# Recurrent phase: progress tracked per sequence, token admission by count, larger token and `z` pools, reordered weight quantisation

A Trainium2 kernel in Tile, reviewed for correctness before it was run.

## The reference

~~~python
import numpy as np
import jax
import jax.numpy as jnp
def _softmax(x, axis=-1):
    return jax.nn.softmax(x, axis=axis)
def _gelu(x):
    return jax.nn.gelu(x, approximate=True)
def _silu(x):
    return jax.nn.silu(x)
def _sigmoid(x):
    return jax.nn.sigmoid(x)
def _layernorm(x, axis=-1, eps=1e-05):
    m = jnp.mean(x, axis=axis, keepdims=True)
    v = jnp.var(x, axis=axis, keepdims=True)
    return (x - m) / jnp.sqrt(v + eps)
def _scatter_add(tgt, idx, src, axis=0):
    return tgt.at[idx].add(src)
def _segment_sum(src, seg, n):
    return jax.ops.segment_sum(src, seg, n)
kernel_name = 'mk_pixart_resid_d1_seqx_r2_48d257'
def setup_inputs(seed: int=0):
    np.random.seed(seed)
    _w = jnp.asarray
    def _rec_inputs():
        import jax
        import jax.numpy as jnp
        _rk = jax.random.key(seed)
        x = 7.22e-05 + 1 * jax.random.normal(jax.random.fold_in(_rk, 1), (8, 512, 512), jnp.float32)
        _lenS = 512 - jax.random.randint(jax.random.fold_in(_rk, 7), (8,), 0, max(1, 512 // 4) + 1, jnp.int32)
        _lenS2 = 512 - jax.random.randint(jax.random.fold_in(_rk, 8), (8,), 0, max(1, 512 // 4) + 1, jnp.int32)
        _ctx_1024P = jax.random.normal(jax.random.fold_in(_rk, 11), (8, 16, 512), jnp.float32)
        _ctx_1024c = jax.random.dirichlet(jax.random.fold_in(_rk, 511), 0.3 * jnp.ones((16,), jnp.float32), (8, 512))
        _ctx_1024t = jnp.einsum('bsk,bkd->bsd', _ctx_1024c, _ctx_1024P)
        _ctx_1024t = _ctx_1024t * jax.lax.rsqrt(jnp.mean(jnp.square(_ctx_1024t)) + 1e-12) * 0.953939
        ctx_1024 = 5.54337e-07 + 0.0180436 * (_ctx_1024t + 0.3 * jax.random.normal(jax.random.fold_in(_rk, 611), (8, 512, 512), jnp.float32))
        cond_1024 = 0.000192168 + 0.0182672 * jax.random.normal(jax.random.fold_in(_rk, 12), (8, 512), jnp.float32)
        return (x, ctx_1024, cond_1024)
    x, ctx_1024, cond_1024 = _rec_inputs()
    def _L0_xcond_setup():
        import jax, jax.numpy as jnp
        import numpy as np
        B, S, H, L = (4, 1024, 512, 4)
        CLAMP_LO, CLAMP_HI = (1e-08, 1.0 - 1e-08)
        LN_EPS = 1e-05
        def _linear_scan(a, b):
            def combine(left, right):
                al, bl = left
                ar, br = right
                return (ar * al, ar * bl + br)
            _, h = jax.lax.associative_scan(combine, (a, b), axis=1)
            return h
        def _mingru(x, Wz, bz, Wh, bh):
            z = jax.nn.sigmoid(jnp.einsum('bsi,hi->bsh', x, Wz) + bz)
            h_tilde = jnp.tanh(jnp.einsum('bsi,hi->bsh', x, Wh) + bh)
            a = jnp.clip(1.0 - z, CLAMP_LO, CLAMP_HI)
            return _linear_scan(a, z * h_tilde)
        def _layernorm(x, gamma, beta):
            mu = jnp.mean(x, axis=-1, keepdims=True)
            var = jnp.mean(jnp.square(x - mu), axis=-1, keepdims=True)
            return (x - mu) * jax.lax.rsqrt(var + LN_EPS) * gamma + beta
        def _stack(x, Wz, bz, Wh, bh, gamma, beta):
            h = x
            for i in range(L):
                h_new = _mingru(h, Wz[i], bz[i], Wh[i], bh[i])
                if i > 0:
                    h_new = h_new + h
                h = _layernorm(h_new, gamma, beta)
            return h
        key = jax.random.key(seed)
        ks = jax.random.split(key, 13)
        s = 1.0 / np.sqrt(H)
        u = lambda k, shape: jax.random.uniform(k, shape, jnp.float32, -s, s)
        return {'x': jax.random.normal(ks[0], (B, S, H), jnp.float32), 'fwd_Wz': u(ks[1], (L, H, H)), 'fwd_bz': u(ks[2], (L, H)), 'fwd_Wh': u(ks[3], (L, H, H)), 'fwd_bh': u(ks[4], (L, H)), 'bwd_Wz': u(ks[5], (L, H, H)), 'bwd_bz': u(ks[6], (L, H)), 'bwd_Wh': u(ks[7], (L, H, H)), 'bwd_bh': u(ks[8], (L, H)), 'fusion_W': u(ks[9], (H, 2 * H)), 'fusion_b': u(ks[10], (H,)), 'ln_gamma': jnp.ones((H,), jnp.float32), 'ln_beta': jnp.zeros((H,), jnp.float32)}
    _L0_xcond_all = _L0_xcond_setup()
    _L0_xcond_in = {k: v for k, v in _L0_xcond_all.items() if k in ('fusion_W', 'fusion_b', 'ln_gamma', 'ln_beta')}
    del _L0_xcond_all
    def _L0_ffn_setup():
        import jax, jax.numpy as jnp
        import numpy as np
        EPS = 1e-06
        LN_EPS = 1e-05
        def _absmean_core(W):
            gamma = jnp.mean(jnp.abs(W)) + EPS
            Ws = W / gamma
            Wq = jnp.sign(Ws) * jnp.minimum(jnp.round(jnp.abs(Ws)), 1.0)
            return (Wq, gamma)
        @jax.custom_vjp
        def absmean(W):
            return _absmean_core(W)[0]
        def _absmean_fwd(W):
            Wq, gamma = _absmean_core(W)
            return (Wq, gamma)
        def _absmean_bwd(gamma, g):
            return (g / gamma,)
        absmean.defvjp(_absmean_fwd, _absmean_bwd)
        def layernorm(x, w, b, eps=LN_EPS):
            mu = jnp.mean(x, axis=-1, keepdims=True)
            var = jnp.mean((x - mu) ** 2, axis=-1, keepdims=True)
            return (x - mu) * jax.lax.rsqrt(var + eps) * w + b
        key = jax.random.key(seed)
        k1, k2, k3 = jax.random.split(key, 3)
        d, h = (512, 2048)
        B, T = (8, 1024)
        return {'x': jax.random.normal(k1, (B, T, d), jnp.float32), 'W_fc': jax.random.normal(k2, (h, d), jnp.float32), 'ln_w': jnp.ones((h,), jnp.float32), 'ln_b': jnp.zeros((h,), jnp.float32), 'W_proj': jax.random.normal(k3, (d, h), jnp.float32)}
    _L0_ffn_all = _L0_ffn_setup()
    _L0_ffn_in = {k: v for k, v in _L0_ffn_all.items() if k in ('W_fc', 'ln_w', 'ln_b', 'W_proj')}
    del _L0_ffn_all
    return {'x': x, 'ctx_1024': ctx_1024, 'cond_1024': cond_1024, 'L0_xcond_fusion_W': _L0_xcond_in['fusion_W'], 'L0_xcond_fusion_b': _L0_xcond_in['fusion_b'], 'L0_xcond_ln_gamma': _L0_xcond_in['ln_gamma'], 'L0_xcond_ln_beta': _L0_xcond_in['ln_beta'], 'L0_ffn_W_fc': _L0_ffn_in['W_fc'], 'L0_ffn_ln_w': _L0_ffn_in['ln_w'], 'L0_ffn_ln_b': _L0_ffn_in['ln_b'], 'L0_ffn_W_proj': _L0_ffn_in['W_proj']}
def reference(x, ctx_1024, cond_1024, L0_xcond_fusion_W, L0_xcond_fusion_b, L0_xcond_ln_gamma, L0_xcond_ln_beta, L0_ffn_W_fc, L0_ffn_ln_w, L0_ffn_ln_b, L0_ffn_W_proj):
    import jax
    import jax.numpy as jnp
    def _L0_xcond_ref(x, fwd_Wz, fwd_bz, fwd_Wh, fwd_bh, bwd_Wz, bwd_bz, bwd_Wh, bwd_bh, fusion_W, fusion_b, ln_gamma, ln_beta):
        import jax, jax.numpy as jnp
        import numpy as np
        B, S, H, L = (4, 1024, 512, 4)
        CLAMP_LO, CLAMP_HI = (1e-08, 1.0 - 1e-08)
        LN_EPS = 1e-05
        def _linear_scan(a, b):
            def combine(left, right):
                al, bl = left
                ar, br = right
                return (ar * al, ar * bl + br)
            _, h = jax.lax.associative_scan(combine, (a, b), axis=1)
            return h
        def _mingru(x, Wz, bz, Wh, bh):
            z = jax.nn.sigmoid(jnp.einsum('bsi,hi->bsh', x, Wz) + bz)
            h_tilde = jnp.tanh(jnp.einsum('bsi,hi->bsh', x, Wh) + bh)
            a = jnp.clip(1.0 - z, CLAMP_LO, CLAMP_HI)
            return _linear_scan(a, z * h_tilde)
        def _layernorm(x, gamma, beta):
            mu = jnp.mean(x, axis=-1, keepdims=True)
            var = jnp.mean(jnp.square(x - mu), axis=-1, keepdims=True)
            return (x - mu) * jax.lax.rsqrt(var + LN_EPS) * gamma + beta
        def _stack(x, Wz, bz, Wh, bh, gamma, beta):
            h = x
            for i in range(L):
                h_new = _mingru(h, Wz[i], bz[i], Wh[i], bh[i])
                if i > 0:
                    h_new = h_new + h
                h = _layernorm(h_new, gamma, beta)
            return h
        h_fwd = _stack(x, fwd_Wz, fwd_bz, fwd_Wh, fwd_bh, ln_gamma, ln_beta)
        h_bwd = _stack(jnp.flip(x, axis=1), bwd_Wz, bwd_bz, bwd_Wh, bwd_bh, ln_gamma, ln_beta)
        h_bwd = jnp.flip(h_bwd, axis=1)
        h_comb = jnp.concatenate([h_fwd, h_bwd], axis=-1)
        return jnp.einsum('bsi,hi->bsh', h_comb, fusion_W) + fusion_b
    def _L0_ffn_ref(x, W_fc, ln_w, ln_b, W_proj):
        import jax, jax.numpy as jnp
        import numpy as np
        EPS = 1e-06
        LN_EPS = 1e-05
        def _absmean_core(W):
            gamma = jnp.mean(jnp.abs(W)) + EPS
            Ws = W / gamma
            Wq = jnp.sign(Ws) * jnp.minimum(jnp.round(jnp.abs(Ws)), 1.0)
            return (Wq, gamma)
        @jax.custom_vjp
        def absmean(W):
            return _absmean_core(W)[0]
        def _absmean_fwd(W):
            Wq, gamma = _absmean_core(W)
            return (Wq, gamma)
        def _absmean_bwd(gamma, g):
            return (g / gamma,)
        absmean.defvjp(_absmean_fwd, _absmean_bwd)
        def layernorm(x, w, b, eps=LN_EPS):
            mu = jnp.mean(x, axis=-1, keepdims=True)
            var = jnp.mean((x - mu) ** 2, axis=-1, keepdims=True)
            return (x - mu) * jax.lax.rsqrt(var + eps) * w + b
        h = jnp.einsum('btd,hd->bth', x, absmean(W_fc))
        h = jax.nn.gelu(h, approximate=False)
        h = layernorm(h, ln_w, ln_b)
        return jnp.einsum('bth,dh->btd', h, absmean(W_proj))
    x = x + _L0_xcond_ref(_layernorm(x, axis=-1), ctx_1024, cond_1024, ctx_1024, cond_1024, ctx_1024, cond_1024, ctx_1024, cond_1024, L0_xcond_fusion_W, L0_xcond_fusion_b, L0_xcond_ln_gamma, L0_xcond_ln_beta)
    x = x + _L0_ffn_ref(_layernorm(x, axis=-1), L0_ffn_W_fc, L0_ffn_ln_w, L0_ffn_ln_b, L0_ffn_W_proj)
    return x
_drawn_inputs = setup_inputs
def setup_inputs(seed=0):
    import zlib
    import numpy as np
    out = dict(_drawn_inputs(seed))
    spreads = {'L0_xcond_ln_gamma': (1.0, 0.2),
     'L0_xcond_ln_beta': (0.0, 0.1),
     'L0_ffn_ln_w': (1.0, 0.2),
     'L0_ffn_ln_b': (0.0, 0.1)}
    factors = {}
    for name, (base, spread) in spreads.items():
        noise = np.random.default_rng([zlib.crc32(name.encode()), seed]).standard_normal(out[name].shape)
        drawn = base * np.exp(spread * noise) if base else spread * noise
        out[name] = jnp.asarray(drawn.astype(out[name].dtype))
    for name, factor in factors.items():
        out[name] = (out[name] * factor).astype(out[name].dtype)
    return out
~~~

## The kernel before

This version passed the check below.

~~~python
from contextlib import ExitStack
import concourse.bass as bass
import concourse.tile as tile
from concourse import mybir
from concourse.bass import ts
from concourse.masks import make_identity
from concourse._compat import with_exitstack
F32 = mybir.dt.float32
F32R = mybir.dt.float32r
AF = mybir.ActivationFunctionType
ALU = mybir.AluOpType
AX = mybir.AxisListType
PSUM = bass.MemoryType.PSUM
P = 128
LN_EPS = 1e-5
Q_EPS = 1e-6
CLAMP_LO = 1e-8
CLAMP_HI = 1.0 - 1e-8
@with_exitstack
def kernel_body(
    ctx: ExitStack,
    tc: tile.TileContext,
    x: bass.AP,
    gru_wT: bass.AP,
    gru_b: bass.AP,
    fus_wT: bass.AP,
    fus_b: bass.AP,
    gamma: bass.AP,
    beta: bass.AP,
    fc_wT: bass.AP,
    ffn_ln_w: bass.AP,
    ffn_ln_b: bass.AP,
    proj_wT: bass.AP,
    out: bass.AP,
):
    nc = tc.nc
    B, S, H = x.shape
    L = gru_wT.shape[0]
    F = fc_wT.shape[1]
    NC_ = H // P
    NT = S // P
    NF = F // P
    NQ = F // 512
    NP_ = NF // NC_
    const = ctx.enter_context(tc.tile_pool(name="const", bufs=1))
    small = ctx.enter_context(tc.tile_pool(name="small", bufs=8))
    wpool = ctx.enter_context(tc.tile_pool(name="wts", bufs=1))
    hp = ctx.enter_context(tc.tile_pool(name="h", bufs=6))
    dram = ctx.enter_context(tc.tile_pool(name="x1", bufs=1, space=bass.MemoryType.DRAM))
    rec = ExitStack()
    ctx.push(rec)
    fusp = rec.enter_context(tc.tile_pool(name="fus", bufs=1))
    tokp = rec.enter_context(tc.tile_pool(name="tok", bufs=11))
    xsp = rec.enter_context(tc.tile_pool(name="xs", bufs=9))
    stgp = rec.enter_context(tc.tile_pool(name="stg", bufs=4))
    x1 = [[dram.tile([P, H], F32, tag=f"x1_{b}_{t}", name=f"x1_{b}_{t}") for t in range(NT)] for b in range(B)]
    gw = [wpool.tile([P, NC_, H], F32, tag=f"w{l}", name=f"gw{l}") for l in range(L)]
    xs = {}
    def load_x(use, b, t):
        xs[use, b, t] = xsp.tile([P, H], F32, tag="xs", name=f"x{use}_{b}_{t}")
        nc.sync.dma_start(out=xs[use, b, t], in_=x[b, ts(t, P), :])
    def load_gw(l):
        nc.scalar.dma_start(out=gw[l], in_=gru_wT[l].rearrange("(c p) h -> p c h", p=P))
    gb = const.tile([P, L, NC_], F32, name="gb")
    gam = const.tile([P, NC_], F32, name="gam")
    bet = const.tile([P, NC_], F32, name="bet")
    fb = const.tile([P, H], F32, name="fb")
    lnw = const.tile([P, NF], F32, name="lnw")
    lnb = const.tile([P, NF], F32, name="lnb")
    for t in range(NT):
        load_x("n", 0, t)
    load_gw(0)
    nc.scalar.dma_start(out=gb, in_=gru_b)
    nc.scalar.dma_start(out=gam, in_=gamma)
    nc.scalar.dma_start(out=bet, in_=beta)
    for t in range(NT):
        load_x("n", 1, t)
    fw = fusp.tile([P, 2 * NC_, H], F32, name="fw")
    nc.scalar.dma_start(out=fb, in_=fus_b.broadcast_to([P, H]))
    nc.scalar.dma_start(out=fw, in_=fus_wT.rearrange("(c p) h -> p c h", p=P))
    for l in range(1, L):
        load_gw(l)
    nc.scalar.dma_start(out=lnw, in_=ffn_ln_w)
    nc.scalar.dma_start(out=lnb, in_=ffn_ln_b)
    ident = const.tile([P, P], F32, name="ident")
    make_identity(nc, ident)
    ones = const.tile([P, P], F32, name="ones")
    nc.vector.memset(ones, 1.0)
    mhalf = const.tile([P, 1], F32, name="mhalf")
    nc.vector.memset(mhalf, -0.5)
    ngb = const.tile([P, L, NC_], F32, name="ngb")
    def stats(parts, name, rs=None):
        st = small.tile([P, NQ, 6], F32, tag="st", name=f"st_{name}")
        for i, p in enumerate(parts):
            nc.vector.bn_stats(st[:, i, :], p)
        mv = small.tile([P, 2], F32, tag="mv", name=f"mv_{name}")
        nc.vector.bn_aggr(mv, st[:, : len(parts), :].rearrange("p n s -> p (n s)"))
        ve = small.tile([P, 1], F32, tag="ve", name=f"ve_{name}")
        nc.vector.tensor_scalar(ve, mv[:, 1:2], LN_EPS, None, ALU.add)
        if rs is None:
            rs = small.tile([P, 1], F32, tag="rs", name=f"rs_{name}")
        nc.gpsimd.tensor_tensor(rs, ve, mhalf, ALU.pow)
        return mv[:, 0:1], rs
    def normalise(dst, src, mu_rs):
        nc.vector.tensor_scalar(dst, src, mu_rs[0], mu_rs[1], ALU.subtract, ALU.mult)
    def ternary(dst, w, hi_lo):
        nc.vector.tensor_scalar(dst, w, hi_lo[1], None, ALU.is_lt)
        nc.vector.scalar_tensor_tensor(dst, w, hi_lo[0], dst.bitcast(F32), ALU.is_gt, ALU.subtract)
    def fc_part(i):
        return fc_wT[ts(i % NC_, P), ts(i // NC_, 512)]
    def proj_part(i):
        return proj_wT[ts(i, P), :]
    NW = NQ * NC_
    fcq, pwq = [], []
    with rec, tc.manual_schedule():
        zp = rec.enter_context(tc.tile_pool(name="z", bufs=14))
        gp = rec.enter_context(tc.tile_pool(name="gate", bufs=3))
        ps_u = rec.enter_context(tc.tile_pool(name="ps_u", bufs=3, space=PSUM))
        ps_t = rec.enter_context(tc.tile_pool(name="ps_t", bufs=3, space=PSUM))
        ps_f = rec.enter_context(tc.tile_pool(name="ps_f", bufs=2, space=PSUM))
        nc.vector.tensor_scalar(ngb, gb, -1.0, None, ALU.mult)
        now = [0]
        state = {}
        xT = {}
        rsv = {}
        turns, backs = [], []
        class Tokens(list):
            def append(self, tile_):
                super().append(tile_)
                self.at = now[0] + 2
        def ready(at):
            if isinstance(at, Tokens):
                return len(at) == NT and at.at <= now[0]
            return at <= now[0]
        def shares(cap_t, cap_b):
            mid, last = [], []
            for q, cap in ((turns, cap_t), (backs, cap_b)):
                for _ in range(cap):
                    if not q or not ready(q[0][0]):
                        break
                    m, e = q.pop(0)[1]()
                    if m is not None:
                        mid.append(m)
                    last.append(e)
            return mid, last
        def tokens(source, tok, rs, name):
            def go():
                src = source()
                mu, r = stats([src], name, rs)
                if tok is None:
                    return None, lambda: None
                nmr = small.tile([P, 1], F32, tag="nmr", name=f"nmr_{name}")
                def mid():
                    nc.vector.scalar_tensor_tensor(nmr, mu, -1.0, r, ALU.mult, ALU.mult)
                def last():
                    tile_ = tokp.tile([P, H], F32, tag="tok", name=f"tok_{name}")
                    nc.scalar.activation(tile_, src, AF.Identity, bias=nmr, scale=r)
                    tok.append(tile_)
                return mid, last
            return go
        def turned(zs, t, name):
            def source():
                pt = ps_t.tile([P, H], F32, tag="pt", name=f"pt_{name}")
                for c in range(NC_):
                    nc.tensor.transpose(pt[:, ts(c, P)], zs[c][:, ts(t, P)], ident)
                return pt
            return source
        def back(toks, dst, c, affine, name):
            def go():
                pf = ps_f.tile([P, S], F32, tag="pf", name=f"pf_{name}")
                for t in range(NT):
                    nc.tensor.transpose(pf[:, ts(t, P)], toks[t][:, ts(c, P)], ident)
                def last():
                    if affine:
                        nc.scalar.activation(
                            dst()[:, c, :], pf, AF.Identity,
                            bias=bet[:, c : c + 1], scale=gam[:, c : c + 1],
                        )
                    else:
                        nc.scalar.copy(dst()[:, c, :], pf)
                return None, last
            return go
        def norm(s, zs, tag):
            toks, at = Tokens(), now[0]
            def dst():
                if s not in state:
                    state[s] = hp.tile([P, NC_, S], F32, tag="h", name=f"h_{s[0]}{s[1]}")
                return state[s]
            for t in range(NT):
                turns.append([at + 1, tokens(turned(zs, t, f"{tag}_{t}"), toks, None, f"{tag}_{t}")])
            for c in range(NC_):
                backs.append([toks, back(toks, dst, c, True, f"{tag}_{c}")])
        def norm_last(s, tag):
            rsv[s] = small.tile([P, NT], F32, tag="rsv", name=f"rsv_{tag}")
            zs = [state[s][:, c, :] for c in range(NC_)]
            for t in range(NT):
                turns.append([now[0] + 1, tokens(turned(zs, t, f"{tag}_{t}"), None, rsv[s][:, t : t + 1], f"{tag}_{t}")])
        def norm_x(b, at, gap):
            toks = Tokens()
            def dst():
                if b not in xT:
                    xT[b] = hp.tile([P, NC_, S], F32, tag="h", name=f"xT_{b}")
                return xT[b]
            for t in range(NT):
                xturns.append([at + gap * t, tokens(lambda t=t: xs["n", b, t], toks, None, f"x{b}_{t}")])
            for c in range(NC_):
                xbacks.append([toks, back(toks, dst, c, False, f"x{b}_{c}")])
        xturns, xbacks = [], []
        def x_shares():
            mid, last = [], []
            for q in (xturns, xbacks):
                if q and ready(q[0][0]):
                    m, e = q.pop(0)[1]()
                    if m is not None:
                        mid.append(m)
                    last.append(e)
            return mid, last
        extra = []
        def slot(work=None, cap_t=1, cap_b=1):
            end = work() if work is not None else None
            mid, last = shares(cap_t, cap_b)
            m, e = x_shares()
            if end is not None:
                end(mid + m)
            else:
                for f in mid + m:
                    f()
            for f in last + e:
                f()
            if extra and extra[0][0] <= now[0]:
                extra.pop(0)[1]()
            now[0] += 1
        def gates(h, l, o, name, scans):
            def work():
                u = ps_u.tile([P, S], F32, tag="u", name=f"u_{name}")
                for c in range(NC_):
                    nc.tensor.matmul(
                        u, lhsT=gw[l][:, c, ts(o, P)], rhs=h[:, c, :],
                        start=(c == 0), stop=(c == NC_ - 1),
                    )
                z = zp.tile([P, S], F32, tag="z", name=f"z_{name}")
                t = gp.tile([P, S], F32, tag="t", name=f"t_{name}")
                a = gp.tile([P, S], F32, tag="a", name=f"a_{name}")
                nc.scalar.activation(a, u, AF.Sigmoid, bias=ngb[:, l, o : o + 1], scale=-1.0)
                nc.scalar.activation(z, u, AF.Sigmoid, bias=gb[:, l, o : o + 1])
                nc.scalar.activation(t, u, AF.Tanh, bias=gb[:, l, o : o + 1])
                def end(mid):
                    nc.vector.tensor_scalar(a, a, CLAMP_HI, CLAMP_LO, ALU.min, ALU.max)
                    nc.vector.tensor_tensor(z, z, t, ALU.mult)
                    for f in mid:
                        f()
                    scans(a, z)
                return end
            return work
        def scan(dst, a, z, backward):
            d = slice(None, None, -1) if backward else slice(None)
            nc.vector.tensor_tensor_scan(dst[:, d], a[:, d], z[:, d], 0.0, ALU.mult, ALU.add)
        def first_layer(b):
            zf, zb = [], []
            h = xT[b]
            for o in range(NC_):
                def scans(a, z, o=o):
                    f = zp.tile([P, S], F32, tag="z", name=f"zf_{b}_{o}")
                    scan(f, a, z, False)
                    scan(z, a, z, True)
                    zf.append(f)
                    zb.append(z)
                slot(gates(h, 0, o, f"{b}_0_{o}", scans))
            state[b, 0] = xT.pop(b)
            now[0] -= 1
            norm((b, 0), zf, f"{b}0_0")
            norm((b, 1), zb, f"{b}1_0")
            now[0] += 1
        def layer(s, l):
            zs = []
            h = state[s]
            for o in range(NC_):
                def scans(a, z, o=o):
                    scan(z, a, z, s[1] == 1)
                    zs.append(z)
                    if l < L - 1:
                        nc.vector.tensor_tensor(z, z, h[:, o, :], ALU.add)
                    elif o == NC_ - 1:
                        for c in range(NC_):
                            nc.vector.tensor_tensor(h[:, c, :], zs[c], h[:, c, :], ALU.add)
                slot(gates(h, l, o, f"{s[0]}{s[1]}_{l}_{o}", scans))
            now[0] -= 1
            if l < L - 1:
                norm(s, zs, f"{s[0]}{s[1]}_{l}")
            else:
                norm_last(s, f"{s[0]}{s[1]}_{l}")
            now[0] += 1
        def fusion(b):
            hs = [state.pop((b, 0)), state.pop((b, 1))]
            rs = [rsv.pop((b, 0)), rsv.pop((b, 1))]
            for t in range(NT):
                def work(t=t):
                    xt = xs["f", b, t]
                    nc.vector.tensor_tensor(xt, xt, fb, ALU.add)
                    pus = []
                    for d in range(2):
                        pu = ps_u.tile([P, H], F32, tag="u", name=f"pu_{b}_{t}_{d}")
                        for c in range(NC_):
                            nc.tensor.matmul(
                                pu, lhsT=hs[d][:, c, ts(t, P)], rhs=fw[:, d * NC_ + c, :],
                                start=(c == 0), stop=(c == NC_ - 1),
                            )
                        pus.append(pu)
                    def end(mid):
                        for f in mid:
                            f()
                        for d in range(2):
                            nc.vector.scalar_tensor_tensor(
                                xt, pus[d], rs[d][:, t : t + 1], xt, ALU.mult, ALU.add
                            )
                        nc.sync.dma_start(out=x1[b][t], in_=xt)
                    return end
                slot(work, 2, 2)
        def settle(*keys):
            while any(k not in state for k in keys) or turns or backs:
                slot(None, 2, 2)
        sums = {n: const.tile([P, NW], F32, name=f"sums_{n}") for n in ("fc", "pw")}
        limits = {}
        def staged(part, i, name):
            w = stgp.tile([P, 512], F32, tag="stg", name=f"{name}_{i}")
            nc.sync.dma_start(out=w, in_=part(i))
            return w
        def absolute(part, i, name):
            w = staged(part, i, f"{name}a")
            nc.scalar.activation(w, w, AF.Abs, accum_out=sums[name][:, i : i + 1])
        def threshold(name):
            tot = const.tile([P, 1], F32, name=f"tot_{name}")
            nc.vector.tensor_reduce(tot, sums[name], AX.X, ALU.add)
            pth = ps_u.tile([P, 512], F32, tag="u", name=f"pth_{name}")
            nc.tensor.matmul(pth[:, 0:1], lhsT=ones, rhs=tot, start=True, stop=True)
            absmean = const.tile([P, 1], F32, name=f"absmean_{name}")
            nc.vector.tensor_scalar(absmean, pth[:, 0:1], 1.0 / (H * F), Q_EPS, ALU.mult, ALU.add)
            hi = const.tile([P, 1], F32, name=f"hi_{name}")
            nc.vector.tensor_scalar(hi, absmean, 0.5, None, ALU.mult)
            lo = const.tile([P, 1], F32, name=f"lo_{name}")
            nc.vector.tensor_scalar(lo, absmean, -0.5, None, ALU.mult)
            limits[name] = (hi, lo)
        def quantised(made, part, i, name, new):
            if i % NC_ == 0:
                made.append(new(i // NC_))
            w = staged(part, i, f"{name}b")
            ternary(made[-1][:, i % NC_, :], w, limits[name])
        def new_fc(i):
            return wpool.tile([P, NC_, 512], F32R, tag=f"w{i}", name=f"fcq{i}")
        def new_pw(i):
            return hp.tile([P, NP_, 512], F32R, tag="h", name=f"pwq{i}")
        def fold_fusion():
            pb = ps_u.tile([P, H], F32, tag="u", name="pb")
            for k in range(2 * NC_):
                c = k % NC_
                nc.tensor.matmul(
                    pb, lhsT=bet[:, c : c + 1].broadcast_to([P, P]), rhs=fw[:, k, :],
                    start=(k == 0), stop=(k == 2 * NC_ - 1),
                )
            nc.vector.tensor_tensor(fb, pb, fb, ALU.add)
            for k in range(2 * NC_):
                c = k % NC_
                nc.vector.tensor_scalar(fw[:, k, :], fw[:, k, :], gam[:, c : c + 1], None, ALU.mult)
            for d in range(2):
                pm = ps_u.tile([P, H], F32, tag="u", name=f"pm_{d}")
                for c in range(NC_):
                    nc.tensor.matmul(
                        pm, lhsT=ones, rhs=fw[:, d * NC_ + c, :], start=(c == 0), stop=(c == NC_ - 1),
                    )
                for c in range(NC_):
                    w = fw[:, d * NC_ + c, :]
                    nc.vector.scalar_tensor_tensor(w, pm, -1.0 / H, w, ALU.mult, ALU.add)
        def load_pair(use, b):
            for t in range(NT):
                load_x(use, b, t)
        norm_x(0, 0, 0)
        norm_x(1, 0, 0)
        while len(xbacks) > NC_:
            slot()
        first_layer(0)
        while xbacks:
            slot()
        first_layer(1)
        fold_fusion()
        settle((0, 0), (0, 1), (1, 0), (1, 1))
        for b in range(0, B, 2):
            last_pair = b + 2 == B
            if b == 0:
                for name, part in (("fc", fc_part), ("pw", proj_part)):
                    for i in range(NW):
                        extra.append([0, lambda n=name, p=part, i=i: absolute(p, i, n)])
                    extra.append([0, lambda n=name: threshold(n)])
            if last_pair:
                at = now[0]
                for i in range(NW):
                    extra.append([at + 16 * (i // NC_), lambda i=i: quantised(fcq, fc_part, i, "fc", new_fc)])
                for i in range(2 * NC_):
                    extra.insert((i // NC_ + 1) * 2 * NC_ - NC_ + i % NC_, [at, lambda i=i: quantised(pwq, proj_part, i, "pw", new_pw)])
            for l in range(1, L):
                for s in ((b, 0), (b, 1), (b + 1, 0), (b + 1, 1)):
                    if l == L - 1 and not last_pair and s[1] == 0:
                        norm_x(s[0] + 2, now[0], 1)
                    if l == L - 2 and not last_pair and s[1] == 1:
                        load_pair("n", s[0] + 2)
                    layer(s, l)
            load_pair("f", b)
            if not last_pair:
                first_layer(b + 2)
            else:
                settle()
            load_pair("f", b + 1)
            fusion(b)
            if not last_pair:
                first_layer(b + 3)
            fusion(b + 1)
        while extra:
            extra.pop(0)[1]()
        for i in range(2 * NC_, NW):
            quantised(pwq, proj_part, i, "pw", new_pw)
    xpool = ctx.enter_context(tc.tile_pool(name="xres", bufs=3))
    pwp = ctx.enter_context(tc.tile_pool(name="rows", bufs=1))
    xres = {}
    tokp = ctx.enter_context(tc.tile_pool(name="ytok", bufs=4))
    ypool = ctx.enter_context(tc.tile_pool(name="y", bufs=2))
    gpool = ctx.enter_context(tc.tile_pool(name="g", bufs=2))
    accp = ctx.enter_context(tc.tile_pool(name="acc", bufs=1))
    ps_h = ctx.enter_context(tc.tile_pool(name="ps_h", bufs=2, space=PSUM))
    ps_x = ctx.enter_context(tc.tile_pool(name="ps_x", bufs=2, space=PSUM))
    ps_o = ctx.enter_context(tc.tile_pool(name="ps_o", bufs=1, space=PSUM))
    parts = []
    for v, name in ((lnw, "lnw"), (lnb, "lnb")):
        hi = const.tile([P, NF], F32R, name=f"{name}_hi")
        lo = const.tile([P, NF], F32R, name=f"{name}_lo")
        nc.vector.tensor_copy(hi, v)
        nc.vector.tensor_tensor(lo, v, hi.bitcast(F32), ALU.subtract)
        parts.append((hi, lo))
    def block_in(b):
        xres[b] = xpool.tile([P, NT, H], F32, tag="x1", name=f"xr{b}")
        for t in range(NT):
            nc.sync.dma_start(out=xres[b][:, t, :], in_=x1[b][t])
        srcs = [xres[b][:, t, :] for t in range(NT)]
        found = [stats([s], f"y{b}_{t}") for t, s in enumerate(srcs)]
        toks = []
        for t in range(NT):
            tok = tokp.tile([P, H], F32, tag="tok", name=f"ytok_{b}_{t}")
            normalise(tok, srcs[t], found[t])
            toks.append(tok)
        hi = ypool.tile([P, NC_, S], F32R, tag="yhi", name=f"yhi_{b}")
        lo = ypool.tile([P, NC_, S], F32R, tag="ylo", name=f"ylo_{b}")
        for c in range(NC_):
            px = ps_x.tile([P, S], F32, tag="px", name=f"py_{b}_{c}")
            for t in range(NT):
                nc.tensor.transpose(px[:, ts(t, P)], toks[t][:, ts(c, P)], ident)
            nc.scalar.copy(hi[:, c, :], px)
            nc.vector.tensor_tensor(lo[:, c, :], px, hi.bitcast(F32)[:, c, :], ALU.subtract)
        return hi, lo
    ys = {0: block_in(0), 1: block_in(1)}
    rows = []
    for (hi, lo), name in zip(parts, ("c1", "c2")):
        pc = ps_x.tile([P, H], F32, tag="px", name=f"p_{name}")
        for k in range(NF):
            for i, part in enumerate((hi, lo)):
                nc.tensor.matmul(
                    pc, lhsT=part[:, k : k + 1].broadcast_to([P, P]), rhs=pwq[k // NP_][:, k % NP_, :],
                    start=(k == 0 and i == 0), stop=(k == NF - 1 and i == 1),
                )
        row = pwp.tile([P, H], F32, tag=name, name=name)
        nc.scalar.copy(row, pc)
        rows.append(row)
    c1, c2 = rows
    def ffn(b):
        yhi, ylo = ys.pop(b)
        for t in range(NT):
            xt = xres[b][:, t, :]
            nc.gpsimd.tensor_tensor(xt, xt, c2, ALU.add)
        po = [ps_o.tile([P, H], F32, tag=f"po{t}", name=f"po_{b}_{t}") for t in range(NT)]
        acc = accp.tile([P, S], F32, tag="acc", name=f"acc_{b}")
        acc2 = accp.tile([P, S], F32, tag="acc2", name=f"acc2_{b}")
        def fc(k):
            ph = ps_h.tile([P, S], F32, tag="ph", name=f"ph_{b}_{k}")
            for c in range(NC_):
                w = fcq[k // NP_][:, c, ts(k % NP_, P)]
                nc.tensor.matmul(ph, lhsT=w, rhs=yhi[:, c, :], start=(c == 0), stop=False)
                nc.tensor.matmul(ph, lhsT=w, rhs=ylo[:, c, :], start=False, stop=(c == NC_ - 1))
            g = gpool.tile([P, S], F32, tag="g", name=f"g_{b}_{k}")
            nc.scalar.activation(g, ph, AF.Gelu)
            ghi = gpool.tile([P, S], F32R, tag="ghi", name=f"ghi_{b}_{k}")
            nc.scalar.activation(ghi, g, AF.Copy, scale=lnw[:, k : k + 1])
            sq = gpool.tile([P, S], F32, tag="sq", name=f"sq_{b}_{k}")
            nc.scalar.activation(sq, g, AF.Square)
            glo = gpool.tile([P, S], F32R, tag="glo", name=f"glo_{b}_{k}")
            nc.vector.scalar_tensor_tensor(
                glo, g, lnw[:, k : k + 1], ghi.bitcast(F32), ALU.mult, ALU.subtract
            )
            return g, sq, ghi, glo
        prev = None
        for k in range(NF + 1):
            cur = fc(k) if k < NF else None
            if prev is not None:
                g, sq, ghi, glo = prev
                kp = k - 1
                for t in range(NT):
                    for i, part in enumerate((ghi, glo)):
                        nc.tensor.matmul(
                            po[t], lhsT=part[:, ts(t, P)], rhs=pwq[kp // NP_][:, kp % NP_, :],
                            start=(kp == 0 and i == 0), stop=(kp == NF - 1 and i == 1),
                        )
                if kp == 0:
                    first = (g, sq)
                elif kp == 1:
                    nc.vector.tensor_tensor(acc, first[0], g, ALU.add)
                    nc.vector.tensor_tensor(acc2, first[1], sq, ALU.add)
                else:
                    nc.vector.tensor_tensor(acc, acc, g, ALU.add)
                    nc.vector.tensor_tensor(acc2, acc2, sq, ALU.add)
            prev = cur
        pst = ps_x.tile([P, 512], F32, tag="px", name=f"pst_{b}")
        for t in range(NT):
            for i, v in enumerate((acc, acc2)):
                nc.tensor.matmul(
                    pst[:, 2 * t + i : 2 * t + i + 1], lhsT=v[:, ts(t, P)], rhs=ones[:, 0:1],
                    start=True, stop=True,
                )
        sums = small.tile([P, NT, 2], F32, tag="sums", name=f"sums_{b}")
        nc.vector.tensor_scalar(
            sums, pst[:, 0 : 2 * NT].rearrange("p (t i) -> p t i", i=2), 1.0 / F, None, ALU.mult
        )
        nmu = small.tile([P, NT], F32, tag="nmu", name=f"nmu_{b}")
        nc.vector.tensor_scalar(nmu, sums[:, :, 0], -1.0, None, ALU.mult)
        var = small.tile([P, NT], F32, tag="var", name=f"var_{b}")
        nc.vector.tensor_tensor(var, nmu, sums[:, :, 0], ALU.mult)
        nc.vector.tensor_tensor(var, var, sums[:, :, 1], ALU.add)
        nc.vector.tensor_scalar(var, var, 0.0, LN_EPS, ALU.max, ALU.add)
        rsg = small.tile([P, NT], F32, tag="rsg", name=f"rsg_{b}")
        nc.gpsimd.tensor_tensor(rsg, var, mhalf.broadcast_to([P, NT]), ALU.pow)
        for t in range(NT):
            xt = xres[b][:, t, :]
            cen = gpool.tile([P, H], F32, tag="sq", name=f"cen_{b}_{t}")
            nc.vector.scalar_tensor_tensor(cen, c1, nmu[:, t : t + 1], po[t], ALU.mult, ALU.add)
            nc.vector.scalar_tensor_tensor(xt, cen, rsg[:, t : t + 1], xt, ALU.mult, ALU.add)
            nc.sync.dma_start(out=out[b, ts(t, P), :], in_=xt)
    for b in range(B):
        ffn(b)
        if b + 2 < B:
            ys[b + 2] = block_in(b + 2)
def kernel(**inputs):
    import numpy as _np
    import concourse.bacc as _bacc
    import concourse.tile as _tile
    from concourse.bass_utils import run_bass_kernel_spmd as _run
    L = 4
    def cols(v):
        return v.reshape(-1, P).T
    x = _np.asarray(inputs["x"])
    cond = _np.asarray(inputs["cond_1024"])[:L]
    laid = {
        "x": x,
        "gru_wT": _np.asarray(inputs["ctx_1024"])[:L].transpose(0, 2, 1),
        "gru_b": cond.reshape(L, -1, P).transpose(2, 0, 1),
        "fus_wT": _np.asarray(inputs["L0_xcond_fusion_W"]).T,
        "fus_b": _np.asarray(inputs["L0_xcond_fusion_b"]).reshape(1, -1),
        "gamma": cols(_np.asarray(inputs["L0_xcond_ln_gamma"])),
        "beta": cols(_np.asarray(inputs["L0_xcond_ln_beta"])),
        "fc_wT": _np.asarray(inputs["L0_ffn_W_fc"]).T,
        "ffn_ln_w": cols(_np.asarray(inputs["L0_ffn_ln_w"])),
        "ffn_ln_b": cols(_np.asarray(inputs["L0_ffn_ln_b"])),
        "proj_wT": _np.asarray(inputs["L0_ffn_W_proj"]).T,
    }
    nc = _bacc.Bacc("TRN2", target_bir_lowering=False, num_devices=1)
    arrays, args = {}, []
    for name, a in laid.items():
        a = _np.ascontiguousarray(a)
        arrays[f"in_{name}_dram"] = a
        args.append(
            nc.dram_tensor(f"in_{name}_dram", a.shape, mybir.dt.from_np(a.dtype), kind="ExternalInput").ap()
        )
    args.append(nc.dram_tensor("out_0_dram", x.shape, F32, kind="ExternalOutput").ap())
    with _tile.TileContext(nc) as tc:
        kernel_body(tc, *args)
    r = _run(nc, [arrays], core_ids=[0])
    return r.results[0]["out_0_dram"]
~~~

## The change

The change drops the global drains (`settle`, `while xbacks`) between the stages of the recurrent phase. Each queued transpose is counted under the sequence it belongs to, and `need` runs extra slots only until that sequence is ready. A `held` counter admits a new token tile only while fewer than `TOK` are outstanding, and the `tok` and `z` pools grow so that adjacent stages can overlap. Quantised weights are queued by `freed(l)` once a GRU layer's weights have had their last use, instead of at a predicted slot number.

~~~diff
--- before.py
+++ after.py
@@ -41,17 +41,18 @@
     NT = S // P
     NF = F // P
     NQ = F // 512
     NP_ = NF // NC_
+    TOK = 12
     const = ctx.enter_context(tc.tile_pool(name="const", bufs=1))
     small = ctx.enter_context(tc.tile_pool(name="small", bufs=8))
     wpool = ctx.enter_context(tc.tile_pool(name="wts", bufs=1))
     hp = ctx.enter_context(tc.tile_pool(name="h", bufs=6))
     dram = ctx.enter_context(tc.tile_pool(name="x1", bufs=1, space=bass.MemoryType.DRAM))
     rec = ExitStack()
     ctx.push(rec)
     fusp = rec.enter_context(tc.tile_pool(name="fus", bufs=1))
-    tokp = rec.enter_context(tc.tile_pool(name="tok", bufs=11))
+    tokp = rec.enter_context(tc.tile_pool(name="tok", bufs=TOK))
     xsp = rec.enter_context(tc.tile_pool(name="xs", bufs=9))
     stgp = rec.enter_context(tc.tile_pool(name="stg", bufs=4))
     x1 = [[dram.tile([P, H], F32, tag=f"x1_{b}_{t}", name=f"x1_{b}_{t}") for t in range(NT)] for b in range(B)]
     gw = [wpool.tile([P, NC_, H], F32, tag=f"w{l}", name=f"gw{l}") for l in range(L)]
@@ -112,9 +113,9 @@
         return proj_wT[ts(i, P), :]
     NW = NQ * NC_
     fcq, pwq = [], []
     with rec, tc.manual_schedule():
-        zp = rec.enter_context(tc.tile_pool(name="z", bufs=14))
+        zp = rec.enter_context(tc.tile_pool(name="z", bufs=18))
         gp = rec.enter_context(tc.tile_pool(name="gate", bufs=3))
         ps_u = rec.enter_context(tc.tile_pool(name="ps_u", bufs=3, space=PSUM))
         ps_t = rec.enter_context(tc.tile_pool(name="ps_t", bufs=3, space=PSUM))
         ps_f = rec.enter_context(tc.tile_pool(name="ps_f", bufs=2, space=PSUM))
@@ -123,34 +124,47 @@
         state = {}
         xT = {}
         rsv = {}
         turns, backs = [], []
+        held = [0]
         class Tokens(list):
             def append(self, tile_):
                 super().append(tile_)
                 self.at = now[0] + 2
         def ready(at):
             if isinstance(at, Tokens):
                 return len(at) == NT and at.at <= now[0]
-            return at <= now[0]
+            return at <= now[0] and held[0] < TOK
         def shares(cap_t, cap_b):
             mid, last = [], []
             for q, cap in ((turns, cap_t), (backs, cap_b)):
                 for _ in range(cap):
                     if not q or not ready(q[0][0]):
                         break
-                    m, e = q.pop(0)[1]()
-                    if m is not None:
-                        mid.append(m)
-                    last.append(e)
+                    take(q, mid, last)
             return mid, last
+        left = {}
+        def queue(q, key, at, go):
+            left[key] = left.get(key, 0) + 1
+            q.append((at, key, go))
+        def take(q, mid, last):
+            _, key, go = q.pop(0)
+            left[key] -= 1
+            m, e = go()
+            if m is not None:
+                mid.append(m)
+            last.append(e)
+        def need(*keys):
+            while any(left.get(k) for k in keys):
+                slot(None, 2, 2)
         def tokens(source, tok, rs, name):
             def go():
                 src = source()
                 mu, r = stats([src], name, rs)
                 if tok is None:
                     return None, lambda: None
                 nmr = small.tile([P, 1], F32, tag="nmr", name=f"nmr_{name}")
+                held[0] += 1
                 def mid():
                     nc.vector.scalar_tensor_tensor(nmr, mu, -1.0, r, ALU.mult, ALU.mult)
                 def last():
                     tile_ = tokp.tile([P, H], F32, tag="tok", name=f"tok_{name}")
@@ -169,8 +183,10 @@
             def go():
                 pf = ps_f.tile([P, S], F32, tag="pf", name=f"pf_{name}")
                 for t in range(NT):
                     nc.tensor.transpose(pf[:, ts(t, P)], toks[t][:, ts(c, P)], ident)
+                if c == NC_ - 1:
+                    held[0] -= NT
                 def last():
                     if affine:
                         nc.scalar.activation(
                             dst()[:, c, :], pf, AF.Identity,
@@ -186,35 +202,32 @@
                 if s not in state:
                     state[s] = hp.tile([P, NC_, S], F32, tag="h", name=f"h_{s[0]}{s[1]}")
                 return state[s]
             for t in range(NT):
-                turns.append([at + 1, tokens(turned(zs, t, f"{tag}_{t}"), toks, None, f"{tag}_{t}")])
+                queue(turns, s, at + 1, tokens(turned(zs, t, f"{tag}_{t}"), toks, None, f"{tag}_{t}"))
             for c in range(NC_):
-                backs.append([toks, back(toks, dst, c, True, f"{tag}_{c}")])
+                queue(backs, s, toks, back(toks, dst, c, True, f"{tag}_{c}"))
         def norm_last(s, tag):
             rsv[s] = small.tile([P, NT], F32, tag="rsv", name=f"rsv_{tag}")
             zs = [state[s][:, c, :] for c in range(NC_)]
             for t in range(NT):
-                turns.append([now[0] + 1, tokens(turned(zs, t, f"{tag}_{t}"), None, rsv[s][:, t : t + 1], f"{tag}_{t}")])
+                queue(turns, s, now[0] + 1, tokens(turned(zs, t, f"{tag}_{t}"), None, rsv[s][:, t : t + 1], f"{tag}_{t}"))
         def norm_x(b, at, gap):
             toks = Tokens()
             def dst():
                 if b not in xT:
                     xT[b] = hp.tile([P, NC_, S], F32, tag="h", name=f"xT_{b}")
                 return xT[b]
             for t in range(NT):
-                xturns.append([at + gap * t, tokens(lambda t=t: xs["n", b, t], toks, None, f"x{b}_{t}")])
+                queue(xturns, b, at + gap * t, tokens(lambda t=t: xs["n", b, t], toks, None, f"x{b}_{t}"))
             for c in range(NC_):
-                xbacks.append([toks, back(toks, dst, c, False, f"x{b}_{c}")])
+                queue(xbacks, b, toks, back(toks, dst, c, False, f"x{b}_{c}"))
         xturns, xbacks = [], []
         def x_shares():
             mid, last = [], []
             for q in (xturns, xbacks):
                 if q and ready(q[0][0]):
-                    m, e = q.pop(0)[1]()
-                    if m is not None:
-                        mid.append(m)
-                    last.append(e)
+                    take(q, mid, last)
             return mid, last
         extra = []
         def slot(work=None, cap_t=1, cap_b=1):
             end = work() if work is not None else None
@@ -226,10 +239,10 @@
                 for f in mid + m:
                     f()
             for f in last + e:
                 f()
-            if extra and extra[0][0] <= now[0]:
-                extra.pop(0)[1]()
+            if extra:
+                extra.pop(0)()
             now[0] += 1
         def gates(h, l, o, name, scans):
             def work():
                 u = ps_u.tile([P, S], F32, tag="u", name=f"u_{name}")
@@ -255,8 +268,9 @@
         def scan(dst, a, z, backward):
             d = slice(None, None, -1) if backward else slice(None)
             nc.vector.tensor_tensor_scan(dst[:, d], a[:, d], z[:, d], 0.0, ALU.mult, ALU.add)
         def first_layer(b):
+            need(b)
             zf, zb = [], []
             h = xT[b]
             for o in range(NC_):
                 def scans(a, z, o=o):
@@ -271,8 +285,9 @@
             norm((b, 0), zf, f"{b}0_0")
             norm((b, 1), zb, f"{b}1_0")
             now[0] += 1
         def layer(s, l):
+            need(s)
             zs = []
             h = state[s]
             for o in range(NC_):
                 def scans(a, z, o=o):
@@ -290,8 +305,9 @@
             else:
                 norm_last(s, f"{s[0]}{s[1]}_{l}")
             now[0] += 1
         def fusion(b):
+            need((b, 0), (b, 1))
             hs = [state.pop((b, 0)), state.pop((b, 1))]
             rs = [rsv.pop((b, 0)), rsv.pop((b, 1))]
             for t in range(NT):
                 def work(t=t):
@@ -315,11 +331,8 @@
                             )
                         nc.sync.dma_start(out=x1[b][t], in_=xt)
                     return end
                 slot(work, 2, 2)
-        def settle(*keys):
-            while any(k not in state for k in keys) or turns or backs:
-                slot(None, 2, 2)
         sums = {n: const.tile([P, NW], F32, name=f"sums_{n}") for n in ("fc", "pw")}
         limits = {}
         def staged(part, i, name):
             w = stgp.tile([P, 512], F32, tag="stg", name=f"{name}_{i}")
@@ -372,50 +385,47 @@
                     nc.vector.scalar_tensor_tensor(w, pm, -1.0 / H, w, ALU.mult, ALU.add)
         def load_pair(use, b):
             for t in range(NT):
                 load_x(use, b, t)
+        def freed(l):
+            for i in range(l * NC_, (l + 1) * NC_):
+                extra.append(lambda i=i: quantised(fcq, fc_part, i, "fc", new_fc))
+            if l < 2:
+                for i in range(l * NC_, (l + 1) * NC_):
+                    extra.append(lambda i=i: quantised(pwq, proj_part, i, "pw", new_pw))
         norm_x(0, 0, 0)
         norm_x(1, 0, 0)
-        while len(xbacks) > NC_:
-            slot()
         first_layer(0)
-        while xbacks:
-            slot()
         first_layer(1)
         fold_fusion()
-        settle((0, 0), (0, 1), (1, 0), (1, 1))
         for b in range(0, B, 2):
             last_pair = b + 2 == B
             if b == 0:
                 for name, part in (("fc", fc_part), ("pw", proj_part)):
                     for i in range(NW):
-                        extra.append([0, lambda n=name, p=part, i=i: absolute(p, i, n)])
-                    extra.append([0, lambda n=name: threshold(n)])
-            if last_pair:
-                at = now[0]
-                for i in range(NW):
-                    extra.append([at + 16 * (i // NC_), lambda i=i: quantised(fcq, fc_part, i, "fc", new_fc)])
-                for i in range(2 * NC_):
-                    extra.insert((i // NC_ + 1) * 2 * NC_ - NC_ + i % NC_, [at, lambda i=i: quantised(pwq, proj_part, i, "pw", new_pw)])
+                        extra.append(lambda n=name, p=part, i=i: absolute(p, i, n))
+                    extra.append(lambda n=name: threshold(n))
             for l in range(1, L):
+                if last_pair:
+                    freed(l - 1)
                 for s in ((b, 0), (b, 1), (b + 1, 0), (b + 1, 1)):
                     if l == L - 1 and not last_pair and s[1] == 0:
                         norm_x(s[0] + 2, now[0], 1)
                     if l == L - 2 and not last_pair and s[1] == 1:
                         load_pair("n", s[0] + 2)
                     layer(s, l)
+            if last_pair:
+                freed(L - 1)
             load_pair("f", b)
             if not last_pair:
                 first_layer(b + 2)
-            else:
-                settle()
             load_pair("f", b + 1)
             fusion(b)
             if not last_pair:
                 first_layer(b + 3)
             fusion(b + 1)
         while extra:
-            extra.pop(0)[1]()
+            extra.pop(0)()
         for i in range(2 * NC_, NW):
             quantised(pwq, proj_part, i, "pw", new_pw)
     xpool = ctx.enter_context(tc.tile_pool(name="xres", bufs=3))
     pwp = ctx.enter_context(tc.tile_pool(name="rows", bufs=1))
~~~

## The check

The check is the build for the chip, then a run in the instruction-level simulator with its race detector on. The run must end, and the outputs must be finite and agree with the reference within bounds. The ways it can end:

A. it passes
B. a data race: two accesses to the same memory (SBUF, PSUM or DRAM) that nothing orders, a PSUM bank conflict among them
C. a semaphore race: a wait that different increments can meet, or an increment or clear that is not ordered with a wait and can change what the wait sees
D. deadlock or hang: instructions wait on each other for ever, whether the build finds the cycle, the simulator stops, or the run times out
E. NaN or inf turns up in an output or on the way
F. wrong values: finite, but they differ from the reference by more than the check allows
G. a read of memory that was never written or still holds another tile's data, or an access out of bounds
H. the build refuses the kernel: no space, an operand or instruction that the hardware rules do not allow, or a check of the builder such as low-precision accumulation
I. the chip stops the program with an error

## The review, before the run

**SBUF space.** In bytes per partition: const about 4.1K, small 3.1K, wts 32K, h 48K, fus 16K, tok 12×2K, xs 9×2K, stg 8K, z 18×2K, gate 12K. The total is about 201 KiB, against 191 KiB before. The Trainium skill's SBUF page gives about 208 KiB usable on trn2, so it fits with roughly 7 KiB spare. This relies on the small tiles being padded to 32 bytes. PSUM is unchanged at 3+3+2 banks.

**Opening overlap, z pool.** `need(0)` runs slots 0–8, and `first_layer(0)` runs 9–12 while the four `xbacks` of sequence 1 drain. `first_layer(1)` then runs 13–16. Eight z tiles of sequence 0 are live while eight more are written, giving 16 of 18. The `(0,0)` turns fall in slots 13–16 and free four. `need((0,0))` runs slots 17–19, and layer 1 starts at 20. Later `first_layer` calls peak near 12.

**Token pool.** `held` rises in `go()` and falls by four when the last `back` has emitted its transposes. The tile is written later, in `last()`. At each write, at most 12 tiles therefore lack an emitted release. The first pair runs with a two-slot lag and peaks at 12 when `norm_x(2)` overlaps layer 3. The next turn is then refused for one slot, `back` c=3 releases four, and work resumes.

**Can `need` spin for ever?** Only if `held` is 12 and no group is complete. The queues `turns` and `xturns` are each FIFO, so each holds at most three tokens of a partial group, six in all. Twelve held means a complete group exists, and its backs are not gated by `held`. `Tokens.at` is read only after `len(at) == NT`. Keys do not collide: `norm_x` uses an int and `norm` a tuple.

**Read before write.** `layer`, `first_layer` and `fusion` call `need` before taking `state`, `xT` or `rsv`. A count of zero means every `last` has been emitted, because `slot` runs the lasts before returning.

**State pool, 6 buffers.** Four states plus `xT_2` and `xT_3` make six. `state[2,1]` is first written after the matmuls of `fusion(0)` have released two tiles. In the last pair, four states plus `pwq0` and `pwq1` make six, with `fusion(5)` already emitted. `pwq2` and `pwq3` come after both final fusions.

**Weight slots.** `freed(l - 1)` is called after all four sequences of layer `l-1` have been emitted, so `fcq` takes tag `w{l-1}` after the last reader of `gw`. Each layer spans at least 16 slots and queues at most eight items. The order is fc 0–3, pw 0–3, fc 4–7, pw 4–7, fc 8–15, and pw 8–15 follow the loop. `made[-1]` is right because the two lists are separate. The 34 absolute and threshold items finish near slot 50, long before quantisation.

**xs pool and the sync queue.** `n2` and `n3` are consumed by about slot 63, and `f0` loads at 68. `f0` and `f1` together take 8 of 9. The last pair loads `f6` and `f7` back to back with no `n` tile live, again 8. No staged load sits behind an xs load that needs a later ACT instruction.

**PSUM per slot.** Two backs plus one xback would want three `pf` tiles from two. In the traced slots with cap 2, `xbacks` is empty or `backs` is empty, so it does not arise. Even then, the PE work that the releasing ACT instruction depends on is all earlier. Two turns fit in three `pt` tiles.

**Ordering and numerics.** Engine dependencies still come from Tile, and no manual semaphore is added. In-place writes to `state[s]` are emitted after the layer's matmuls and residual adds. The arithmetic is unchanged.

**Least trusted place:** the SBUF total, then the slot order in layer 3, where `norm_x` fills all 12 tokens.

Chances: A 0.88, B 0.01, C 0.01, D 0.04, E 0.005, F 0.015, G 0.01, H 0.025, I 0.005.

Forecast: A

## The result

The version passed the check. It also gave the right result on a Trainium2 chip.

## An earlier try

An earlier version of this change deadlocked:

~~~text
DeadlockException: Deadlock detected!
Tile xf_1_1_2841 (needed by I-2842, InstDMACopy from kernel.py::61) is waiting for a slot of tag 'xs' of pool 'xs' (bufs=9); all of that tag's slots are held by xf_0_0_2713, xf_0_1_2715, xf_0_2_2717, xf_0_3_2719, xf_1_0_2839, xn_3_0_1859, xn_3_1_1861, xn_3_2_1863, xn_3_3_1865.
Tile tok_11_2_3_2312 (needed by I-2313, InstActivation from kernel.py::168) is waiting for a slot of tag 'tok' of pool 'tok' (bufs=11); all of that tag's slots are held by tok_10_2_0_1984, tok_10_2_1_2032, tok_10_2_2_2079, tok_10_2_3_2128, tok_11_2_0_2177, tok_11_2_1_2230, tok_11_2_2_2270, tok_x2_0_2082, tok_x2_1_2131, tok_x2_2_2180, tok_x2_3_2233.
Tile pf_10_2_2_2340 (needed by I-2341, InstMatmult from kernel.py::183) is waiting for a slot of tag 'pf' of pool 'ps_f' (bufs=2); all of that tag's slots are held by pf_10_2_1_2298, pf_x2_0_2303.
If the tiles on a line above must be live at the same time, raise bufs= for their tag or give some of them another tag.
  line 579, in kernel: with _tile.TileContext(nc) as tc:
~~~

From that version to this one:

~~~diff
--- before.py
+++ after.py
@@ -42,6 +42,7 @@
     NF = F // P
     NQ = F // 512
     NP_ = NF // NC_
+    TOK = 12
     const = ctx.enter_context(tc.tile_pool(name="const", bufs=1))
     small = ctx.enter_context(tc.tile_pool(name="small", bufs=8))
     wpool = ctx.enter_context(tc.tile_pool(name="wts", bufs=1))
@@ -50,7 +51,7 @@
     rec = ExitStack()
     ctx.push(rec)
     fusp = rec.enter_context(tc.tile_pool(name="fus", bufs=1))
-    tokp = rec.enter_context(tc.tile_pool(name="tok", bufs=11))
+    tokp = rec.enter_context(tc.tile_pool(name="tok", bufs=TOK))
     xsp = rec.enter_context(tc.tile_pool(name="xs", bufs=9))
     stgp = rec.enter_context(tc.tile_pool(name="stg", bufs=4))
     x1 = [[dram.tile([P, H], F32, tag=f"x1_{b}_{t}", name=f"x1_{b}_{t}") for t in range(NT)] for b in range(B)]
@@ -113,7 +114,7 @@
     NW = NQ * NC_
     fcq, pwq = [], []
     with rec, tc.manual_schedule():
-        zp = rec.enter_context(tc.tile_pool(name="z", bufs=14))
+        zp = rec.enter_context(tc.tile_pool(name="z", bufs=18))
         gp = rec.enter_context(tc.tile_pool(name="gate", bufs=3))
         ps_u = rec.enter_context(tc.tile_pool(name="ps_u", bufs=3, space=PSUM))
         ps_t = rec.enter_context(tc.tile_pool(name="ps_t", bufs=3, space=PSUM))
@@ -124,6 +125,7 @@
         xT = {}
         rsv = {}
         turns, backs = [], []
+        held = [0]
         class Tokens(list):
             def append(self, tile_):
                 super().append(tile_)
@@ -131,7 +133,7 @@
         def ready(at):
             if isinstance(at, Tokens):
                 return len(at) == NT and at.at <= now[0]
-            return at <= now[0]
+            return at <= now[0] and held[0] < TOK
         def shares(cap_t, cap_b):
             mid, last = [], []
             for q, cap in ((turns, cap_t), (backs, cap_b)):
@@ -161,6 +163,7 @@
                 if tok is None:
                     return None, lambda: None
                 nmr = small.tile([P, 1], F32, tag="nmr", name=f"nmr_{name}")
+                held[0] += 1
                 def mid():
                     nc.vector.scalar_tensor_tensor(nmr, mu, -1.0, r, ALU.mult, ALU.mult)
                 def last():
@@ -181,6 +184,8 @@
                 pf = ps_f.tile([P, S], F32, tag="pf", name=f"pf_{name}")
                 for t in range(NT):
                     nc.tensor.transpose(pf[:, ts(t, P)], toks[t][:, ts(c, P)], ident)
+                if c == NC_ - 1:
+                    held[0] -= NT
                 def last():
                     if affine:
                         nc.scalar.activation(
@@ -235,8 +240,8 @@
                     f()
             for f in last + e:
                 f()
-            if extra and extra[0][0] <= now[0]:
-                extra.pop(0)[1]()
+            if extra:
+                extra.pop(0)()
             now[0] += 1
         def gates(h, l, o, name, scans):
             def work():
@@ -381,6 +386,12 @@
         def load_pair(use, b):
             for t in range(NT):
                 load_x(use, b, t)
+        def freed(l):
+            for i in range(l * NC_, (l + 1) * NC_):
+                extra.append(lambda i=i: quantised(fcq, fc_part, i, "fc", new_fc))
+            if l < 2:
+                for i in range(l * NC_, (l + 1) * NC_):
+                    extra.append(lambda i=i: quantised(pwq, proj_part, i, "pw", new_pw))
         norm_x(0, 0, 0)
         norm_x(1, 0, 0)
         first_layer(0)
@@ -391,21 +402,19 @@
             if b == 0:
                 for name, part in (("fc", fc_part), ("pw", proj_part)):
                     for i in range(NW):
-                        extra.append([0, lambda n=name, p=part, i=i: absolute(p, i, n)])
-                    extra.append([0, lambda n=name: threshold(n)])
-            if last_pair:
-                at = now[0]
-                for i in range(NW):
-                    extra.append([at + 16 * (i // NC_), lambda i=i: quantised(fcq, fc_part, i, "fc", new_fc)])
-                for i in range(2 * NC_):
-                    extra.insert((i // NC_ + 1) * 2 * NC_ - NC_ + i % NC_, [at, lambda i=i: quantised(pwq, proj_part, i, "pw", new_pw)])
+                        extra.append(lambda n=name, p=part, i=i: absolute(p, i, n))
+                    extra.append(lambda n=name: threshold(n))
             for l in range(1, L):
+                if last_pair:
+                    freed(l - 1)
                 for s in ((b, 0), (b, 1), (b + 1, 0), (b + 1, 1)):
                     if l == L - 1 and not last_pair and s[1] == 0:
                         norm_x(s[0] + 2, now[0], 1)
                     if l == L - 2 and not last_pair and s[1] == 1:
                         load_pair("n", s[0] + 2)
                     layer(s, l)
+            if last_pair:
+                freed(L - 1)
             load_pair("f", b)
             if not last_pair:
                 first_layer(b + 2)
@@ -415,7 +424,7 @@
                 first_layer(b + 3)
             fusion(b + 1)
         while extra:
-            extra.pop(0)[1]()
+            extra.pop(0)()
         for i in range(2 * NC_, NW):
             quantised(pwq, proj_part, i, "pw", new_pw)
     xpool = ctx.enter_context(tc.tile_pool(name="xres", bufs=3))
~~~

## Why

**The token tiles decide it, and the earlier try shows how.** In that try `tok` had 11 buffers and nothing limited how many tokens were admitted. The code order around the stall is as follows.

1. PE writes `pf_10_2_1` and `pf_x2_0`, which fills both `pf` buffers.
2. ACT is to write `tok_11_2_3`.
3. ACT is to empty those two `pf` tiles. `shares` takes `turns` before `backs`, and `for f in last + e:` runs the endings in that order.
4. PE is to write `pf_10_2_2`, and after it `pf_10_2_3`.

The printed numbers fit one slot. After `pf_x2_0_2303` come four transposes, then the clamp, product, `nmr` and scan, then the token at 2312 and its instruction I-2313.

The write of `tok_11_2_3` needs a slot. The 11 holders are four tiles of `10_2`, three of `11_2` and four of `x2`. A tile of `10_2` is free only after the transposes into `pf_10_2_3`. Those follow `pf_10_2_2` on PE, which waits for one of the two `pf` tiles to be emptied. The tiles of `x2` and `11_2` likewise need transposes into later `pf` tiles. Both emptyings stand on ACT behind the token write, so the cycle closes. The `xs` line follows from it: the ACT readers of `xn_3_*` stand later on ACT, so `xf_1_1` finds nine full slots.

**What now orders it.** `return at <= now[0] and held[0] < TOK` admits a token only if fewer than 12 are unreleased. `held[0] += 1` runs in `go()`, at admission. `held[0] -= NT` runs once the last `back` of a group has emitted its transposes, and each `back` reads all four tokens of the group. A token write can therefore wait only for transposes already emitted, so that wait points backward in code order.

- Counting in `last()` instead would let two takes in one slot both pass at 11 (not run).
- Releasing at `c == 0` could bring forward waits back (not run).

**The gate cannot starve the backs.** `backs` and `xbacks` wait on `Tokens`, a branch that does not test `held`. Each turn queue is first in, first out, so it holds at most three tokens of an incomplete group. With 12 held, some complete group can drain.

**Reading state too early.** `need` loops while `any(left.get(k) for k in keys)`. `slot` runs every `last` before it returns, so a zero count means that all writes of that state are emitted. Without it `first_layer` would look up `xT[b]` too soon (not run).

**Weights that change owner.** `freed(l - 1)` runs before layer `l`, after every reader of `gw[l - 1]` is emitted. Calling `freed(l)` there would put DVE writes that wait for layer `l`'s matmuls ahead of DVE work those matmuls need (not run). `if l < 2` keeps `hp` at four states plus two `pwq` tiles. A third would wait for fusion, which stands later (not run).

**What the evidence leaves open.** The twelfth buffer, the count, the larger `z` pool and the new `extra` order came together. At the printed stall 12 buffers would have held the three groups, so no run shows that the count is needed as well. The earlier try's ACT and PE were past the opening with 14 `z` buffers, so `z` was not what stopped it there. The exact SBUF total and the peak slot numbers were not printed.

## On a chip

The check counts a PSUM bank conflict among the data races, and the simulator run reported none. The Trainium skill's PSUM page says the hardware itself neither arbitrates nor stalls on such a collision. Here the chip run gave the right result; nothing shown says how often it ran or whether the change made it faster.

## The review in hindsight

The forecast was right. The deciding step was "At each write, at most 12 tiles therefore lack an emitted release": it counts admissions against emitted releases in code order, which is the property the earlier try lacked. The second decisive step was the argument that each first-in, first-out queue holds at most three tokens of a partial group, so `need` cannot spin for ever.

The second item under least trust, "the slot order in layer 3, where `norm_x` fills all 12 tokens", is the region where the earlier try deadlocked. The message lists 11 holders and one waiter there, which also makes twelve.

One thing was thin. The review treated `tok` and `pf` in separate paragraphs, while the cycle in the earlier try ran through both, because the token write stands ahead of the `pf` emptyings on ACT. The conclusion survives, since `ready` for `turns` is tested before that slot's backs lower `held`. `ready` for `xturns` is tested after them, but its token write stands behind those backs' `pf` emptyings on ACT. The refusal count, "refused for one slot", is a hand trace that no run confirms. The two-slot lag agrees with the earlier try's numbers, where `tok_10_2_2_2079` and `tok_x2_0_2082` fall in one slot.

## What to carry to other kernels

When global drains are removed so that stages overlap, write out for each pool the code order of the write that needs a slot and of the last reader that frees one; every such wait should point backward. Trace two pools together when one engine writes the first and empties the second, because the cycle can run through both. A count that limits admission should rise when work is taken and fall only when the last reader is emitted, and the work that lowers it must not be gated by it.
